# A change to a kernel

A Trainium2 kernel in Tile for eight cores. Each change is traced through the code before it is run; then its result is given, and at the end why.

## The inputs

From the reference program:

~~~python
kernel_name = 'mk_sandwich_d1_jaxref_r8_52352d'
~~~

The reference program's inputs, by name, type and shape, before any split over the cores:

~~~text
L0_attn_x: bfloat16 [8, 512, 256]
L0_attn_wq: bfloat16 [256, 2048]
L0_attn_bq: bfloat16 [2048]
L0_attn_wkv: bfloat16 [256, 1024]
L0_attn_bkv: bfloat16 [1024]
L0_attn_wo: bfloat16 [2048, 256]
L0_ffn_gate_w: bfloat16 [64, 256]
L0_ffn_w_gate: bfloat16 [64, 256, 176]
L0_ffn_w_up: bfloat16 [64, 256, 176]
L0_ffn_w_down: bfloat16 [64, 176, 256]
L0_ffn_sh_gate: bfloat16 [352, 256]
L0_ffn_sh_up: bfloat16 [352, 256]
L0_ffn_sh_down: bfloat16 [256, 352]
~~~

## The kernel

This version passes the check below.

~~~python
import math
import numpy as np
import ml_dtypes
import concourse.bass as bass
import concourse.tile as tile
from concourse import mybir
A = mybir.AluOpType
AF = mybir.ActivationFunctionType
BF = mybir.dt.bfloat16
F16 = mybir.dt.float16
F32 = mybir.dt.float32
U32 = mybir.dt.uint32
I32 = mybir.dt.int32
RG = [list(range(8))]
EPS = 1e-5
NH, NG, D, E, T = 16, 4, 128, 256, 512
SC = 1.0 / math.sqrt(128.0)
def input_shard_spec():
    s8 = ("core_a", "core_b", "hbm")
    return {
        "L0_attn_x": (s8, None, None),
        "L0_ffn_w_gate": (s8, None, None),
        "L0_ffn_w_up": (s8, None, None),
        "L0_ffn_w_down": (s8, None, None),
    }
def _consts():
    p = np.arange(128)
    pos = np.arange(T, dtype=np.float32)[:, None]
    i = np.arange(0, D, 2, dtype=np.float32)
    inv = np.exp(-(np.log(np.float32(10000.0)) * i / D)).astype(np.float32)
    ang = pos * inv
    pe = np.zeros((T, D), np.float32)
    pe[:, 0::2] = np.sin(ang)
    pe[:, 1::2] = np.cos(ang)
    f32 = np.zeros((128, 512 + 128 + 2), np.float32)
    f32[:, 0:512] = pe.T
    f32[:, 512:640] = np.arange(128)[None, :]
    f32[:, 640] = p % 64
    bf = np.zeros((128, 128 * 4 + 512 + 8), np.float32)
    bf[:, 0:128] = np.eye(128)
    bf[:, 128:256] = (p[:, None] <= p[None, :])
    e, tl = p % 8, p // 8
    bf[:, 256:384] = (e[:, None] == e[None, :]) & (tl[:, None] < tl[None, :])
    bf[:, 384:512] = (e[:, None] == e[None, :])
    se, sc = np.arange(512) // 64, np.arange(512) % 64
    bf[:, 512:1024] = np.where(e[:, None] == se[None, :], sc[None, :], -1)
    for q in range(2):
        a = tl + 16 * q
        bf[:, 1024 + 4 * q:1028 + 4 * q] = np.stack([(a % 4) * 8 + a // 4, 0 * a + 1, (a % 4) * 128, (a // 4) * 16], 1)
    f16 = np.concatenate([np.eye(128, dtype=np.float16), np.tile(np.arange(1, 1025, dtype=np.float16)[None, :], (128, 1))], 1)
    rk = np.repeat((-512.0 * np.arange(8, dtype=np.float32))[:, None], 128, 1)
    return f32, bf.astype(ml_dtypes.bfloat16), f16, rk
def kernel(tc, ins, outs):
    nc = tc.nc
    out = outs[0]
    x = ins["L0_attn_x"]
    cf, cb, c16, crk = _consts()
    d_cf = nc.inline_tensor(cf, name="c_f32")
    d_cb = nc.inline_tensor(cb, name="c_bf")
    d_c16 = nc.inline_tensor(c16, name="c_f16")
    d_crk = nc.inline_tensor(crk, name="c_rk")
    h_all = nc.dram_tensor("h_all", (4096, 256), F16)
    pid = nc.sync.partition_id()
    from contextlib import ExitStack
    with ExitStack() as st:
        cp = st.enter_context(tc.sbuf_pool(name="const", bufs=1))
        wk = st.enter_context(tc.sbuf_pool(name="work", bufs=1))
        ast = ExitStack()
        rot = st.enter_context(tc.sbuf_pool(name="rot", bufs=3))
        mo = st.enter_context(tc.sbuf_pool(name="moe", bufs=1))
        at = ast.enter_context(tc.sbuf_pool(name="attn", bufs=1))
        art = ast.enter_context(tc.sbuf_pool(name="attnrot", bufs=3))
        nc.scalar.preload_act_table_set("natural_log_exp_and_others")
        epst = cp.tile([128, 1], F32, name="epst")
        nc.vector.memset(epst[:], EPS)
        shf = cp.tile([128, 1], F32, name="shf")
        nc.vector.memset(shf[:], -4.0)
        x_sb = cp.tile([128, 4, E], BF, name="x_sb")
        c16_sb = cp.tile([128, 1152], F16, name="c16_sb")
        wkv = cp.tile([128, 2, 1024], BF, name="wkv")
        wq = cp.tile([128, 2, 2048], BF, name="wq")
        peT_t = cp.tile([128, 512], F32, name="peT_t")
        b24 = cp.tile([24, 128], BF, name="b24")
        bv = cp.tile([128, 4, 128], BF, name="bv")
        wo = cp.tile([128, 16, 256], BF, name="wo")
        cb_sb = cp.tile([128, cb.shape[1]], BF, name="cb_sb")
        cf_sb = cp.tile([128, 130], F32, name="cf_sb")
        def ldq(eng, g):
            eng.dma_start(out=wq[:, :, g * 512:(g + 1) * 512], in_=ins["L0_attn_wq"][:, g * 512:(g + 1) * 512].rearrange("(k p) n -> p k n", p=128))
        xr = x[0].rearrange("(a p) f -> p a f", p=128)
        nc.sync.dma_start(out=x_sb[:, 0:2, :], in_=xr[:, 0:2, :])
        nc.scalar.dma_start(out=x_sb[:, 2:4, :], in_=xr[:, 2:4, :])
        nc.sync.dma_start(out=c16_sb[:, 0:128], in_=d_c16[:, 0:128])
        nc.scalar.dma_start(out=b24[0:16, :], in_=ins["L0_attn_bq"].rearrange("(h p) -> h p", p=128))
        nc.scalar.dma_start(out=b24[16:24, :], in_=ins["L0_attn_bkv"].rearrange("(h p) -> h p", p=128))
        nc.sync.dma_start(out=wkv[:], in_=ins["L0_attn_wkv"].rearrange("(k p) n -> p k n", p=128))
        nc.scalar.dma_start(out=peT_t[:], in_=d_cf[:, 0:512])
        ldq(nc.sync, 0)
        nc.scalar.dma_start(out=bv[:], in_=ins["L0_attn_bkv"].rearrange("(g c d) -> c g d", g=4, c=2)[1].partition_broadcast(128))
        ldq(nc.sync, 1)
        ldq(nc.sync, 2)
        nc.sync.dma_start(out=wo[:], in_=ins["L0_attn_wo"].rearrange("(h p) n -> p h n", p=128))
        ldq(nc.sync, 3)
        gw_r = cp.tile([64, 256], BF, name="gw_r")
        nc.sync.dma_start(out=gw_r[:], in_=ins["L0_ffn_gate_w"][:, :])
        nc.sync.dma_start(out=c16_sb[:, 128:1152], in_=d_c16[:, 128:1152])
        nc.sync.dma_start(out=cb_sb[:], in_=d_cb[:, :])
        nc.sync.dma_start(out=cf_sb[:], in_=d_cf[:, 512:642])
        shg_r = cp.tile([88, 2, 4, 256], BF, name="shg_r")
        nc.sync.dma_start(out=shg_r[:, 0], in_=ins["L0_ffn_sh_gate"].rearrange("(k p) n -> p k n", p=88))
        nc.sync.dma_start(out=shg_r[:, 1], in_=ins["L0_ffn_sh_up"].rearrange("(k p) n -> p k n", p=88))
        shd_r = cp.tile([128, 2, 352], BF, name="shd_r")
        nc.sync.dma_start(out=shd_r[:], in_=ins["L0_ffn_sh_down"].rearrange("(k p) n -> p k n", p=128))
        rk_sb = cp.tile([128, 1], F32, name="rk_sb")
        nc.sync.dma_start(out=rk_sb[:], in_=d_crk[bass.ds(pid, 1), :].rearrange("a p -> p a"), allow_slow_non_contiguous=True)
        wg = cp.tile([128, 8, 2, 176], BF, name="wg")
        nc.sync.dma_start(out=wg[:], in_=ins["L0_ffn_w_gate"].rearrange("e (p k) f -> p e k f", p=128))
        wu = cp.tile([128, 8, 2, 176], BF, name="wu")
        nc.sync.dma_start(out=wu[:], in_=ins["L0_ffn_w_up"].rearrange("e (p k) f -> p e k f", p=128))
        wd = cp.tile([88, 8, 2, 256], BF, name="wd")
        nc.sync.dma_start(out=wd[:], in_=ins["L0_ffn_w_down"].rearrange("e (k p) f -> p e k f", p=88))
        ident = cb_sb[:, 0:128]
        idb = cp.tile([24, 24], BF, name="idb")
        id16 = c16_sb[:, 0:128]
        triu = cb_sb[:, 128:256]
        lst = cb_sb[:, 256:384]
        eqm = cb_sb[:, 384:512]
        cmt = cb_sb[:, 512:1024]
        peT = peT_t[:]
        iota1 = c16_sb[:, 128:1152]
        iota = cf_sb[:, 0:128]
        cvec = cf_sb[:, 128:129]
        bq = cp.tile([128, 24], F32, name="bq")
        ones = cp.tile([128, 128], BF, name="ones")
        nc.gpsimd.memset(ones[:], 1.0)
        onesb = cp.tile([128, 1], BF, name="onesb")
        nc.vector.memset(onesb[:], 1.0)
        zer = cp.tile([128, 512], BF, name="zer")
        nc.gpsimd.memset(zer[:], 0.0)
        def lnstat(src, tag):
            s6 = rot.tile([128, 6], F32, name="s6", tag="s6")
            mv = rot.tile([128, 2], F32, name="mv", tag="mv" + tag)
            lv = rot.tile([128, 1], F32, name="lv", tag="lv")
            rs = rot.tile([128, 1], F32, name="rs", tag="rs" + tag)
            nc.vector.bn_stats(s6[:], src)
            nc.vector.bn_aggr(mv[:], s6[:])
            nc.scalar.activation(out=lv[:], in_=mv[:, 1:2], func=AF.Ln, bias=epst[:])
            nc.scalar.activation(out=rs[:], in_=lv[:], func=AF.Exp, scale=-0.5)
            return mv[:, 0:1], rs[:]
        xnT = at.tile([128, 2, T], F16, name="xnT")
        QT = at.tile([128, NH, T], F16, name="QT")
        KT = at.tile([128, NG, T], F16, name="KT")
        V = at.tile([128, 4, NG, 132], F16, name="V")
        recs = wk.tile([128, 4, NH], F32, name="recs")
        x1 = wk.tile([128, 4, E], F32, name="x1")
        hb = wk.tile([128, 4, E], F16, name="hb")
        hT = wk.tile([128, 2, T], F16, name="hT")
        gwT = cp.tile([128, 2, 64], BF, name="gwT")
        shgT = cp.tile([128, 2, 2, 352], BF, name="shgT")
        shdT = cp.tile([88, 4, 256], BF, name="shdT")
        wsend = wk.tile([128, 8, 4, 8], BF, name="wsend")
        nc.gpsimd.memset(V[:, :, :, 128:129], 1.0)
        with ExitStack() as ps:
            pS = ps.enter_context(tc.psum_pool(name="pS", bufs=3))
            pM = ps.enter_context(tc.psum_pool(name="pM", bufs=3))
            pW = ps.enter_context(tc.psum_pool(name="pW", bufs=2))
            xn = at.tile([128, 4, E], F16, name="xn")
            for t in range(4):
                m_, r_ = lnstat(x_sb[:, t, :], "1")
                nc.vector.tensor_scalar(out=xn[:, t, :], in0=x_sb[:, t, :], scalar1=m_, scalar2=r_, op0=A.subtract, op1=A.mult)
            nc.vector.tensor_copy(idb[:], id16[0:24, 0:24])
            bp = pM.tile([128, 24], BF, name="bp", tag="m")
            nc.tensor.transpose(bp[:], b24[:], idb[:])
            nc.vector.tensor_copy(bq[:], bp[:])
            for k in range(2):
                tp = pM.tile([128, T], F16, name="tp", tag="m")
                for t in range(4):
                    nc.tensor.transpose(tp[:, t * 128:(t + 1) * 128], xn[:, t, k * 128:(k + 1) * 128], id16)
                nc.scalar.copy(xnT[:, k, :], tp[:])
            def proj(dst, w, c0, bcol):
                q = pM.tile([128, T], F32, name="q", tag="m")
                for k in range(2):
                    nc.tensor.matmul(q[:], lhsT=w[:, k, c0:c0 + 128], rhs=xnT[:, k, :], start=(k == 0), stop=(k == 1))
                nc.vector.scalar_tensor_tensor(out=dst, in0=q[:], scalar=bq[:, bcol:bcol + 1], in1=peT, op0=A.add, op1=A.add)
            def vproj(t):
                q = pM.tile([128, T], F32, name="q", tag="m")
                for k in range(2):
                    nc.tensor.matmul(q[:].rearrange("p (g d) -> p g d", g=4), lhsT=xnT[:, k, t * 128:(t + 1) * 128], rhs=wkv[:, k, :].rearrange("p (g c d) -> p g c d", g=4, c=2)[:, :, 1, :], start=(k == 0), stop=(k == 1))
                nc.vector.tensor_tensor(out=V[:, t, :, 0:128], in0=q[:].rearrange("p (g d) -> p g d", g=4), in1=bv[:], op=A.add)
            def qk(g):
                proj(KT[:, g, :], wkv, g * 256, 16 + 2 * g)
                for u in range(4):
                    proj(QT[:, 4 * g + u, :], wq, (4 * g + u) * 128, 4 * g + u)
            PT, OS = {}, {}
            def scores(i, g):
                P = art.tile([128, 4, 4, 128], F16, name="P", tag="P")
                PT[(i, g)] = P
                for j in [i] + list(range(i)):
                    sp = pS.tile([128, 4, 128], F32, name="s", tag="s")
                    nc.tensor.matmul(sp[:], lhsT=KT[:, g, j * 128:(j + 1) * 128], rhs=QT[:, 4 * g:4 * g + 4, i * 128:(i + 1) * 128], start=True, stop=True)
                    nc.scalar.activation(out=P[:, j], in_=sp[:], func=AF.Exp, scale=SC, bias=shf[:])
                    if j == i:
                        nc.gpsimd.affine_select(out=P[:, j], in_=P[:, j], pattern=[[0, 4], [1, 128]], compare_op=A.is_ge, fill=0.0, base=0, channel_multiplier=-1)
            def pv(i, g):
                P = PT.pop((i, g))
                Osb = art.tile([128, 4, D], F16, name="Osb", tag="Osb")
                OS[(i, g)] = Osb
                for v in range(2):
                    o = pM.tile([128, 2, 132], F32, name="o", tag="m")
                    for w in range(2):
                        u = 2 * v + w
                        for n, j in enumerate(list(range(i)) + [i]):
                            nc.tensor.matmul(o[:, w, 0:129], lhsT=P[:, j, u, :], rhs=V[:, j, g, 0:129], start=(n == 0), stop=(n == i))
                    rc = recs[:, i, 4 * g + 2 * v:4 * g + 2 * v + 2]
                    nc.vector.reciprocal(rc, o[:, :, 128])
                    if i < 2 and v == 1:
                        for w in range(2):
                            nc.scalar.activation(out=Osb[:, 2 + w, :], in_=o[:, w, 0:128], func=AF.Copy, scale=rc[:, w:w + 1])
                    else:
                        nc.vector.tensor_tensor(out=Osb[:, 2 * v:2 * v + 2, :], in0=o[:, :, 0:128], in1=rc.unsqueeze(2).to_broadcast([128, 2, 128]), op=A.mult)
            AC = {}
            OTS = {}
            def otr(i, g):
                Osb = OS.pop((i, g))
                OT = art.tile([128, 4, 128], F16, name="OT", tag="OT")
                tp = pM.tile([128, 4, 128], F16, name="tp2", tag="m")
                for u in range(4):
                    nc.tensor.transpose(tp[:, u, :], Osb[:, u, :], id16)
                if i < 2:
                    nc.scalar.copy(OT[:], tp[:])
                else:
                    nc.vector.tensor_copy(OT[:], tp[:])
                OTS[(i, g)] = OT
            def omm(i, g):
                OT = OTS.pop((i, g))
                if g == 0:
                    AC[i] = pW.tile([128, 256], F32, name="acc", tag="acc")
                for u in range(4):
                    h = 4 * g + u
                    nc.tensor.matmul(AC[i][:], lhsT=OT[:, u, :], rhs=wo[:, h, :], start=(h == 0), stop=(h == NH - 1))
            def wprep():
                tp = pM.tile([128, 2, 64], BF, name="tg", tag="m")
                for k in range(2):
                    nc.tensor.transpose(tp[:, k, :], gw_r[:, k * 128:(k + 1) * 128], ident[0:64, 0:64])
                nc.vector.tensor_copy(gwT[:], tp[:])
                for a in range(2):
                    for k in range(2):
                        tp = pM.tile([128, 352], BF, name="tg", tag="m")
                        for f in range(4):
                            nc.tensor.transpose(tp[:, f * 88:(f + 1) * 88], shg_r[:, a, f, k * 128:(k + 1) * 128], ident[0:88, 0:88])
                        nc.vector.tensor_copy(shgT[:, a, k, :], tp[:])
                for f2 in range(2):
                    tp = pM.tile([88, 2, 256], BF, name="tg", tag="m")
                    for f in range(2):
                        for k in range(2):
                            ff = f2 * 2 + f
                            nc.tensor.transpose(tp[:, f, k * 128:(k + 1) * 128], shd_r[:, k, ff * 88:(ff + 1) * 88], ident)
                    nc.vector.tensor_copy(shdT[:, f2 * 2:f2 * 2 + 2, :], tp[:])
            def post_a(i, acc):
                m_, r_ = lnstat(acc[:], "2")
                x1p = rot.tile([128, E], F32, name="x1p", tag="x1p")
                nc.vector.scalar_tensor_tensor(out=x1p[:], in0=acc[:], scalar=r_, in1=x_sb[:, i, :], op0=A.mult, op1=A.add)
                mr = rot.tile([128, 1], F32, name="mr", tag="mr")
                m2, r2_ = lnstat(x1p[:], "3")
                nc.vector.tensor_scalar(out=hb[:, i, :], in0=x1p[:], scalar1=m2, scalar2=r2_, op0=A.subtract, op1=A.mult)
                nc.vector.tensor_tensor(out=mr[:], in0=m_, in1=r_, op=A.mult)
                nc.gpsimd.tensor_scalar(out=x1[:, i, :], in0=x1p[:], scalar1=mr[:], scalar2=None, op0=A.subtract)
            def post_b(i):
                tp = pM.tile([128, 2, 128], F16, name="tp3", tag="m")
                for k in range(2):
                    nc.tensor.transpose(tp[:, k, :], hb[:, i, k * 128:(k + 1) * 128], id16)
                nc.scalar.copy(hT[:, :, i * 128:(i + 1) * 128], tp[:])
                lg = pM.tile([128, 64], F32, name="lg", tag="m")
                for k in range(2):
                    nc.tensor.matmul(lg[:], lhsT=hT[:, k, i * 128:(i + 1) * 128], rhs=gwT[:, k, :], start=(k == 0), stop=(k == 1))
                top8 = rot.tile([128, 8], F32, name="top8", tag="top8")
                nmx = rot.tile([128, 1], F32, name="nmx", tag="nmx")
                pr_ = rot.tile([128, 64], F32, name="pr_", tag="pr_")
                sm = rot.tile([128, 1], F32, name="sm", tag="sm")
                nc.vector.max(top8[:], lg[:])
                nc.vector.tensor_scalar(out=nmx[:], in0=top8[:, 0:1], scalar1=-1.0, scalar2=None, op0=A.mult)
                nc.scalar.activation(out=pr_[:], in_=lg[:], func=AF.Exp, bias=nmx[:], accum_out=sm[:])
                rsm = rot.tile([128, 1], F32, name="rsm", tag="rsm")
                nc.vector.reciprocal(rsm[:], sm[:])
                nc.vector.tensor_scalar(out=pr_[:], in0=pr_[:], scalar1=rsm[:], scalar2=1e-30, op0=A.mult, op1=A.max)
                nc.vector.scalar_tensor_tensor(out=wsend[:, :, i, :], in0=lg[:].rearrange("p (s e) -> p s e", s=8), scalar=top8[:, 5:6], in1=pr_[:].rearrange("p (s e) -> p s e", s=8), op0=A.is_ge, op1=A.mult)
            units = []
            for g in range(4):
                units += [(0, g), (1, g)]
            units += [(2, g) for g in range(4)] + [(3, g) for g in range(4)]
            qk(0)
            vproj(0)
            scores(0, 0)
            vproj(1)
            for n, (i, g) in enumerate(units):
                if n + 1 < 16:
                    scores(*units[n + 1])
                if n > 0:
                    otr(*units[n - 1])
                pv(i, g)
                if i == 0 and g < 3:
                    qk(g + 1)
                if (i, g) in ((0, 3), (1, 3)):
                    vproj(2 + i)
                if n > 0:
                    omm(*units[n - 1])
                if (i, g) == (1, 3):
                    post_a(0, AC.pop(0))
                if (i, g) == (2, 0):
                    post_a(1, AC.pop(1))
                    wprep()
                if (i, g) == (2, 1):
                    post_b(0)
                if (i, g) == (2, 2):
                    post_b(1)
                if (i, g) == (3, 0):
                    post_a(2, AC.pop(2))
                if (i, g) == (3, 2):
                    post_b(2)
            otr(3, 3)
            omm(3, 3)
            ok1 = wk.tile([128, 64], F32, name="ok1")
            ok2 = wk.tile([128, 64], F32, name="ok2")
            okc = wk.tile([128, 1], F32, name="okc")
            okb = wk.tile([128, 1], BF, name="okb")
            flag = wk.tile([1, 1], I32, name="flag")
            rf = recs[:].rearrange("p a h -> p (a h)")
            nc.vector.tensor_scalar(out=ok1[:], in0=rf, scalar1=2e-8, scalar2=None, op0=A.is_ge)
            nc.vector.scalar_tensor_tensor(out=ok2[:], in0=rf, scalar=20.0, in1=ok1[:], op0=A.is_le, op1=A.mult, accum_out=okc[:])
            nc.vector.tensor_copy(okb[:], okc[:])
            fp = pM.tile([1, 1], F32, name="fp", tag="m")
            nc.tensor.matmul(fp[:], lhsT=okb[:], rhs=onesb[:], start=True, stop=True)
            nc.vector.tensor_scalar(out=flag[:], in0=fp[:], scalar1=8192.0, scalar2=None, op0=A.not_equal)
            def exact(i):
                n = i + 1
                acc = AC[3]
                nc.tensor.matmul(acc[:], lhsT=zer[:, 0:128], rhs=zer[:, 0:256], start=True, stop=False, skip_group_check=True)
                with tc.For_i(0, 4) as g, tc.For_i(0, 4) as u:
                    sp = pS.tile([128, 4, 128], F32, name="s", tag="s")
                    nc.tensor.matmul(sp[:, 0:n, :], lhsT=QT[:, bass.ds(g * 4 + u, 1), i * 128:(i + 1) * 128].rearrange("p a t -> p (a t)"), rhs=KT[:, bass.ds(g, 1), 0:n * 128].rearrange("p a (j s) -> p (a j) s", s=128), start=True, stop=True)
                    sc = art.tile([128, 4, 128], F32, name="sc", tag="sc", bufs=2)
                    nc.scalar.activation(out=sc[:, 0:n, :], in_=sp[:, 0:n, :], func=AF.Copy, scale=SC)
                    nc.gpsimd.affine_select(out=sc[:, i], in_=sc[:, i], pattern=[[-1, 128]], compare_op=A.is_ge, fill=-3e38, base=0, channel_multiplier=1)
                    nm = rot.tile([128, 1], F32, name="nm", tag="nm")
                    dn = rot.tile([128, 1], F32, name="dn", tag="dn")
                    nc.vector.tensor_reduce(out=nm[:], in_=sc[:, 0:n, :], axis=mybir.AxisListType.XY, op=A.max, negate=True)
                    nc.scalar.activation(out=sc[:, 0:n, :], in_=sc[:, 0:n, :], func=AF.Exp, bias=nm[:], accum_out=dn[:])
                    nc.vector.reciprocal(dn[:], dn[:])
                    P = art.tile([128, 4, 128], F16, name="Pn", tag="Osb")
                    nc.vector.tensor_scalar(out=P[:, 0:n, :], in0=sc[:, 0:n, :], scalar1=dn[:], scalar2=None, op0=A.mult)
                    tp = pM.tile([128, 4, 128], F16, name="tp4", tag="m")
                    for j in range(n):
                        nc.tensor.transpose(tp[:, j, :], P[:, j, :], id16)
                    PTn = art.tile([128, 4, 128], F16, name="PTn", tag="OT")
                    nc.vector.tensor_copy(PTn[:, 0:n, :], tp[:, 0:n, :])
                    ot = pM.tile([128, 128], F32, name="ot", tag="m")
                    for j in range(n):
                        nc.tensor.matmul(ot[:], lhsT=V[:, j, bass.ds(g, 1), 0:128].rearrange("p a d -> p (a d)"), rhs=PTn[:, j, :], start=(j == 0), stop=(j == i))
                    OTn = art.tile([128, 128], F16, name="OTn", tag="OTn", bufs=2)
                    nc.scalar.copy(OTn[:], ot[:])
                    nc.tensor.matmul(acc[:], lhsT=OTn[:], rhs=wo[:, bass.ds(g * 4 + u, 1), :].rearrange("p a d -> p (a d)"), start=False, stop=False, skip_group_check=True)
            fv = nc.values_load(flag[0:1, 0:1], min_val=0, max_val=1)
            with tc.If(fv != 0, preferred_fallthrough_block=False):
                for i in range(4):
                    exact(i)
                    if i < 3:
                        post_a(i, AC[3])
                        post_b(i)
            def send_h(t):
                with tc.collective(replica_groups=RG, shared_outs=[h_all[t * 1024:(t + 1) * 1024, :]], sems=1, stream="h%d" % t) as cc:
                    (r1,) = cc.sems
                    inc = cc.remote_dma_broadcast_einops(h_all[t * 1024:(t + 1) * 1024, :], hb[:, t, :], remote_sem=r1, repeat="R p f -> S (R p) f")
                    cc.wait_inc(r1, inc, acquire=[h_all[t * 1024:(t + 1) * 1024, :]])
            for t in range(3):
                send_h(t)
            post_a(3, AC.pop(3))
            send_h(3)
            post_b(3)
        ast.close()
        mo2 = st.enter_context(tc.sbuf_pool(name="moe2", bufs=1, reuse_waits="tile"))
        wr = wk.tile([128, 256], BF, name="wr")
        with tc.collective(replica_groups=RG, shared_outs=[wr[:]], sems=1, stream="w") as cc:
            (r2,) = cc.sems
            inc = cc.remote_dma_broadcast_einops(wr[:].rearrange("p (r c) -> p r c", r=8), wsend[:].rearrange("p s t e -> p s (t e)"), remote_sem=r2, rearrange="R p S c -> S p R c")
            cc.wait_inc(r2, inc, acquire=[wr[:]])
        wdone = wk.tile([128, 1], BF, name="wdone")
        wmark = nc.gpsimd.tensor_copy(wdone[:], wsend[:, 0, 3, 0:1])
        x1c = mo.tile([128, 4, E], F32, name="x1c")
        with tc.issue_after(wmark.ins):
            with tc.collective(replica_groups=RG, shared_outs=[x1c[:]], sems=1, stream="x") as cc:
                (r6,) = cc.sems
                inc = cc.remote_dma_broadcast_einops(x1c[:], x1[:], remote_sem=r6, rearrange="R (q S) t f -> S (R q) t f")
                cc.wait_inc(r6, inc, acquire=[x1c[:]])
        hc = mo.tile([128, 4, E], F16, name="hc")
        hv = h_all.rearrange("(t r q c) f -> c t r q f", r=8, t=4, q=16)
        for t in range(4):
            nc.sync.dma_start(out=hc[:, t, :], in_=hv[bass.ds(pid, 1), t])
        with ExitStack() as ps:
            ET = mybir.EngineType
            ps.enter_context(tc.manual_schedule(engines={ET.PE, ET.DVE, ET.Activation}))
            pM = ps.enter_context(tc.psum_pool(name="qM", bufs=5))
            pY = ps.enter_context(tc.psum_pool(name="qY", bufs=1))
            y01 = [pY.tile([128, 256], F32, name="yacc%d" % a) for a in range(2)]
            y23 = pY.tile([128, 2, 256], F32, name="yacc23")
            yacc = [y01[0][:], y01[1][:], y23[:, 0, :], y23[:, 1, :]]
            actT = mo.tile([88, 4, T], BF, name="actT")
            hcT = mo.tile([128, 2, T], F16, name="hcT")
            SG = {}
            def hcprep():
                for t in range(4):
                    tp = pM.tile([128, 2, 128], F16, name="tp5", tag="m")
                    for k in range(2):
                        nc.tensor.transpose(tp[:, k, :], hc[:, t, k * 128:(k + 1) * 128], id16)
                    nc.scalar.copy(hcT[:, :, t * 128:(t + 1) * 128], tp[:])
            def sgup(f):
                pp = []
                for a in range(2):
                    q = pM.tile([88, T], F32, name="sg", tag="m")
                    for k in range(2):
                        nc.tensor.matmul(q[:], lhsT=shgT[:, a, k, f * 88:(f + 1) * 88], rhs=hcT[:, k, :], start=(k == 0), stop=(k == 1))
                    pp.append(q)
                sg = rot.tile([88, T], F32, name="sgs", tag="sgs", bufs=4)
                nc.scalar.activation(out=sg[:], in_=pp[0][:], func=AF.Silu)
                SG[f] = (sg, pp[1])
            def sgmul(f):
                sg, u = SG.pop(f)
                nc.vector.tensor_tensor(out=actT[:, f, :], in0=sg[:], in1=u[:], op=A.mult)
            def sgdown():
                nc.tensor.matmul(y23[:].rearrange("p a f -> p (a f)"), lhsT=zer[:, 0:128], rhs=zer[:], start=True, stop=False, skip_group_check=True)
                for t in range(4):
                    for f in range(4):
                        nc.tensor.matmul(yacc[t], lhsT=actT[:, f, t * 128:(t + 1) * 128], rhs=shdT[:, f, :], start=(f == 0 and t < 2), stop=False, skip_group_check=True)
            m = wk.tile([128, 256], BF, name="m")
            nc.vector.tensor_scalar(out=m[:], in0=wr[:], scalar1=0.0, scalar2=None, op0=A.is_gt)
            cps = pM.tile([128, 2, 128], F32, name="cps", tag="m")
            wps = pM.tile([128, 2, 128], F32, name="wps", tag="m")
            for q in range(2):
                nc.tensor.matmul(cps[:, q, :], lhsT=m[:, q * 128:(q + 1) * 128], rhs=triu, start=True, stop=True)
            for q in range(2):
                nc.tensor.matmul(wps[:, q, :], lhsT=wr[:, q * 128:(q + 1) * 128], rhs=ident, start=True, stop=True)
            tbl = wk.tile([128, 2, 262], BF, name="tbl")
            cn2 = wk.tile([128, 2, 1], BF, name="cn2")
            nc.vector.tensor_copy(cn2[:], cps[:, :, 127:128])
            nc.scalar.copy(tbl[:, :, 0:128], cps[:])
            nc.scalar.copy(tbl[:, :, 134:262], wps[:])
            ppx = pM.tile([128, 2], F32, name="ppx", tag="m")
            nc.tensor.matmul(ppx[:, 0:1], lhsT=lst, rhs=cn2[:, 0, :], start=True, stop=True)
            nc.tensor.matmul(ppx[:, 1:2], lhsT=eqm, rhs=cn2[:, 0, :], start=True, stop=False)
            nc.tensor.matmul(ppx[:, 1:2], lhsT=lst, rhs=cn2[:, 1, :], start=False, stop=True)
            nc.vector.tensor_copy(tbl[:, :, 129:133], cb_sb[:, 1024:1032].rearrange("p (q c) -> p q c", q=2))
            nc.vector.memset(tbl[:, :, 133:134], 0.0)
            pex = wk.tile([128, 2, 1], F32, name="pex")
            pin = wk.tile([128, 2, 1], F32, name="pin")
            nc.vector.tensor_copy(pex[:, :, 0], ppx[:])
            hs = wk.tile([128, 2, 512], BF, name="hs")
            lt = wk.tile([128, 2, 512], BF, name="lt")
            hcprep()
            def mklt(q, c):
                nc.vector.tensor_scalar(out=lt[:, q, c:c + 256], in0=cmt[:, c:c + 256], scalar1=pex[:, q, :], scalar2=None, op0=A.is_ge)
            def mkhs(q, c):
                nc.vector.scalar_tensor_tensor(out=hs[:, q, c:c + 256], in0=cmt[:, c:c + 256], scalar=pin[:, q, :], in1=lt[:, q, c:c + 256], op0=A.is_lt, op1=A.mult)
            nc.vector.tensor_tensor(out=pin[:], in0=pex[:], in1=cn2[:], op=A.add)
            mklt(0, 0)
            mklt(1, 0)
            nc.vector.tensor_scalar(out=tbl[:, :, 128:129], in0=pex[:], scalar1=200.0, scalar2=None, op0=A.min)
            mkhs(0, 0)
            mkhs(1, 0)
            mklt(0, 256)
            mklt(1, 256)
            cnt = wk.tile([128, 4], F32, name="cnt")
            wsl = wk.tile([128, 4], F32, name="wsl")
            tok = wk.tile([128, 4], F32, name="tok")
            aux = wk.tile([128, 4, 4], F32, name="aux")
            toku = wk.tile([128, 4], U32, name="toku")
            xg = wk.tile([128, 4, 256], F16, name="xg")
            rr = wk.tile([128, 4], F32, name="rr")
            GP = {}
            def gat(s):
                gp = pM.tile([128, 262], F32, name="gp", tag="m")
                GP[s] = gp
                for q in range(2):
                    nc.tensor.matmul(gp[:], lhsT=hs[:, q, s * 128:(s + 1) * 128], rhs=tbl[:, q, :], start=(q == 0), stop=(q == 1))
            def ir(s):
                nc.vector.tensor_tensor(out=rr[:, s:s + 1], in0=cvec, in1=GP[s][:, 128:129], op=A.subtract)
            def ic(s):
                jk = rot.tile([128, 128], BF, name="jk", tag="jk")
                nc.vector.tensor_scalar(out=jk[:], in0=GP[s][:, 0:128], scalar1=rr[:, s:s + 1], scalar2=0.0, op0=A.is_le, op1=A.add, accum_out=cnt[:, s:s + 1])
            def it(s):
                nc.vector.scalar_tensor_tensor(out=tok[:, s:s + 1], in0=GP[s][:, 129:130], scalar=128.0, in1=cnt[:, s:s + 1], op0=A.mult, op1=A.add)
            def iu(s):
                nc.vector.tensor_copy(toku[:, s:s + 1], tok[:, s:s + 1])
                return nc.gpsimd.indirect_dma_start(out=xg[:, s, :], out_offset=None, in_=h_all[:, :], in_offset=bass.IndirectOffsetOnAxis(ap=toku[:, s:s + 1], axis=0))
            gat(0)
            gat(1)
            ir(0)
            ic(0)
            ir(1)
            it(0)
            ic(1)
            iu(0)
            mkhs(0, 256)
            it(1)
            mkhs(1, 256)
            iu(1)
            gat(2)
            gat(3)
            ir(2)
            ic(2)
            ir(3)
            it(2)
            ic(3)
            iu(2)
            it(3)
            for s in range(4):
                nc.scalar.copy(aux[:, s, :], GP[s][:, 129:133])
            lastg = iu(3)
            for s in range(4):
                jk2 = rot.tile([128, 128], F32, name="jk2", tag="jk2")
                nc.vector.scalar_tensor_tensor(out=jk2[:], in0=iota, scalar=cnt[:, s:s + 1], in1=GP[s][:, 134:262], op0=A.is_equal, op1=A.mult, accum_out=wsl[:, s:s + 1])
            dst = wk.tile([128, 4], F32, name="dst")
            qv = wk.tile([128, 4], F32, name="qv")
            lamp = wk.tile([128, 4, 2], BF, name="lamp")
            oh = wk.tile([128, 4, 8], BF, name="oh")
            ohr = wk.tile([128, 4, 8], F32, name="ohr")
            rk1 = wk.tile([128, 4], F32, name="rk1")
            zz = wk.tile([128, 4], F32, name="zz")
            qi = wk.tile([128, 4], F32, name="qi")
            ov = wk.tile([128, 4], F32, name="ov")
            ovs = wk.tile([128, 1], F32, name="ovs")
            ovb = wk.tile([128, 1], BF, name="ovb")
            val = aux[:, :, 1]
            dstu = wk.tile([128, 4], U32, name="dstu")
            nc.vector.tensor_scalar(out=dstu[:], in0=toku[:], scalar1=7, scalar2=None, op0=A.bitwise_and)
            nc.vector.tensor_copy(dst[:], dstu[:])
            nc.vector.tensor_tensor(out=oh[:], in0=dst[:].unsqueeze(2).to_broadcast([128, 4, 8]), in1=iota[:, 0:8].unsqueeze(1).to_broadcast([128, 4, 8]), op=A.is_equal)
            nc.vector.tensor_tensor(out=oh[:], in0=oh[:], in1=val.unsqueeze(2).to_broadcast([128, 4, 8]), op=A.mult)
            sgup(0)
            sgmul(0)
            rps = pM.tile([128, 4, 8], F32, name="rps", tag="m")
            nc.tensor.matmul(rps[:], lhsT=triu, rhs=oh[:], start=True, stop=False, skip_group_check=True)
            for a in range(1, 4):
                nc.tensor.matmul(rps[:, a:4, :], lhsT=ones[:], rhs=oh[:, 0:4 - a, :], start=False, stop=(a == 3), skip_group_check=True)
            nc.vector.tensor_tensor(out=qv[:], in0=cnt[:], in1=dst[:], op=A.subtract)
            nc.vector.tensor_scalar(out=lamp[:, :, 1], in0=qv[:], scalar1=0.125, scalar2=1.0, op0=A.mult, op1=A.add)
            nc.vector.tensor_tensor(out=lamp[:, :, 0], in0=aux[:, :, 2], in1=aux[:, :, 3], op=A.add)
            sgup(1)
            sgmul(1)
            nc.vector.tensor_tensor(out=ohr[:], in0=oh[:], in1=rps[:], op=A.mult)
            nc.vector.tensor_reduce(out=rk1[:], in_=ohr[:], axis=mybir.AxisListType.X, op=A.add)
            nc.vector.scalar_tensor_tensor(out=zz[:], in0=rk1[:], scalar=128.5, in1=val, op0=A.is_lt, op1=A.mult)
            nc.vector.scalar_tensor_tensor(out=qi[:], in0=dst[:], scalar=128.0, in1=rk1[:], op0=A.mult, op1=A.add)
            nc.vector.tensor_tensor(out=qi[:], in0=qi[:], in1=zz[:], op=A.mult)
            sel = mo.tile([128, 4, 1024], BF, name="sel")
            def mksel(s):
                nc.vector.tensor_scalar(out=sel[:, s, :], in0=iota1, scalar1=qi[:, s:s + 1], scalar2=None, op0=A.is_equal)
            nc.vector.scalar_tensor_tensor(out=ov[:], in0=val, scalar=1.0, in1=zz[:], op0=A.mult, op1=A.subtract, accum_out=ovs[:])
            nc.vector.tensor_copy(ovb[:], ovs[:])
            mksel(0)
            mksel(1)
            sgup(2)
            sgmul(2)
            mksel(2)
            mksel(3)
            sgup(3)
            sgmul(3)
            bT = wk.tile([128, 2, 512], F16, name="bT")
            for k in range(2):
                tp = pM.tile([128, 512], F16, name="tp", tag="m")
                for s in range(4):
                    nc.tensor.transpose(tp[:, s * 128:(s + 1) * 128], xg[:, s, :].rearrange("p (q k) -> p k q", k=2)[:, k, :], id16)
                (nc.vector.tensor_copy if k == 0 else nc.scalar.copy)(bT[:, k, :], tp[:])
            ga = wk.tile([88, 2, 8, 64], BF, name="ga")
            EG = {}
            def egup(f):
                pp = []
                for w in (wg, wu):
                    q = pM.tile([88, 8, 64], F32, name="eg", tag="m")
                    for e in range(8):
                        for k in range(2):
                            nc.tensor.matmul(q[:, e, :], lhsT=w[:, e, k, f * 88:(f + 1) * 88], rhs=bT[:, k, e * 64:(e + 1) * 64], start=(k == 0), stop=(k == 1))
                    pp.append(q)
                sg = rot.tile([88, 8, 64], F32, name="egs", tag="sgs", bufs=4)
                nc.scalar.activation(out=sg[:], in_=pp[0][:], func=AF.Silu)
                EG[f] = (sg, pp[1])
            def egmul(f):
                sg, u = EG[f]
                nc.vector.tensor_tensor(out=ga[:, f], in0=sg[:], in1=u[:], op=A.mult)
            egup(0)
            egup(1)
            lp = pM.tile([128, 9, 2], F32, name="lp", tag="m")
            nc.tensor.matmul(lp[:, 8, 0:1], lhsT=ones[:], rhs=ovb[:], start=True, stop=True)
            for d in range(8):
                for s in range(4):
                    nc.tensor.matmul(lp[:, d, :], lhsT=sel[:, s, d * 128:(d + 1) * 128], rhs=lamp[:, s, :], start=(s == 0), stop=(s == 3))
            lsend = wk.tile([128, 8, 4], BF, name="lsend")
            lrecv = wk.tile([128, 8, 4], BF, name="lrecv")
            nc.vector.tensor_copy(lsend[:, :, 0:2], lp[:, 0:8, :])
            nc.vector.tensor_copy(lsend[:, :, 2:4], lp[:, 8:9, 0:1].to_broadcast([128, 8, 2]))
            with tc.collective(replica_groups=RG, shared_outs=[lrecv[:]], sems=1, stream="t") as cc:
                (r3,) = cc.sems
                with tc.issue_after(lastg.ins):
                    inc = cc.remote_dma_broadcast_einops(lrecv[:], lsend[:], remote_sem=r3, rearrange="R p S c -> S p R c")
                cc.wait_inc(r3, inc, acquire=[lrecv[:]])
            hcT = mo.tile([128, 2, T], F16, name="hcT")
            egmul(0)
            egmul(1)
            lam = wk.tile([128, 8], F32, name="lam")
            ovr = wk.tile([1, 1], F32, name="ovr")
            oflag = wk.tile([1, 1], I32, name="oflag")
            C = mo.tile([128, 8, 512], BF, name="C")
            def mkC():
                nc.vector.tensor_tensor(out=lam[:], in0=lrecv[:, :, 0], in1=lrecv[:, :, 1], op=A.add)
                nc.vector.tensor_reduce(out=ovr[:], in_=lrecv[0:1, :, 2], axis=mybir.AxisListType.X, op=A.add)
                nc.vector.tensor_scalar(out=oflag[:], in0=ovr[:], scalar1=0.0, scalar2=None, op0=A.is_gt)
                for j in range(8):
                    nc.vector.tensor_scalar(out=C[:, j, :], in0=iota1[:, 0:512], scalar1=lam[:, j:j + 1], scalar2=None, op0=A.is_equal)
            sq = rot.tile([88, 1], F32, name="sq", tag="sq")
            nc.scalar.activation(out=sq[:], in_=EG[1][0][:, 7, 0:1], func=AF.Sqrt, scale=0.0)
            dsend = wk.tile([128, 4, 256], BF, name="dsend")
            for s in range(4):
                q = pM.tile([128, 256], F32, name="ed", tag="m")
                for u in range(2):
                    e = 2 * s + u
                    for f in range(2):
                        nc.tensor.matmul(q[u * 64:(u + 1) * 64, :], lhsT=ga[:, f, e, :], rhs=wd[:, e, f, :], start=(f == 0), stop=(f == 1))
                if s % 2 == 0:
                    nc.vector.tensor_scalar(out=dsend[:, s, :], in0=q[:], scalar1=wsl[:, s:s + 1], scalar2=None, op0=A.mult)
                else:
                    nc.scalar.activation(out=dsend[:, s, :], in_=q[:], func=AF.Copy, scale=wsl[:, s:s + 1])
            mkC()
            psend = mo.tile([128, 8, 256], BF, name="psend")
            precv = mo.tile([128, 8, 256], BF, name="precv")
            for d in range(8):
                q = pM.tile([128, 256], F32, name="pk", tag="m")
                for s in range(4):
                    nc.tensor.matmul(q[:], lhsT=sel[:, s, d * 128:(d + 1) * 128], rhs=dsend[:, s, :], start=(s == 0), stop=(s == 3))
                (nc.vector.tensor_copy if d % 2 == 0 else nc.scalar.copy)(psend[:, d, :], q[:])
            with tc.collective(replica_groups=RG, shared_outs=[precv[:]], sems=1, stream="p") as cc:
                (r8,) = cc.sems
                inc = cc.remote_dma_broadcast_einops(precv[:], psend[:], remote_sem=r8, rearrange="R p S c -> S p R c")
                cc.wait_inc(r8, inc, acquire=[precv[:]])
            sgdown()
            fv2 = nc.values_load(oflag[0:1, 0:1], min_val=0, max_val=1)
            with tc.If(fv2 != 0, preferred_fallthrough_block=False):
                code = wk.tile([128, 4], F32, name="code")
                cder = wk.tile([128, 8, 4], F32, name="cder")
                dall = mo2.tile([128, 4, 8, 256], BF, name="dall")
                Cf = mo2.tile([128, 8, 512], BF, name="Cf")
                nc.vector.scalar_tensor_tensor(out=code[:], in0=qv[:], scalar=0.125, in1=aux[:, :, 2], op0=A.mult, op1=A.add)
                nc.vector.tensor_tensor(out=code[:], in0=code[:], in1=aux[:, :, 3], op=A.add)
                nc.vector.scalar_tensor_tensor(out=code[:], in0=dst[:], scalar=512.0, in1=code[:], op0=A.mult, op1=A.add)
                nc.vector.scalar_tensor_tensor(out=code[:], in0=code[:], scalar=1.0, in1=ov[:], op0=A.add, op1=A.mult)
                with tc.collective(replica_groups=RG, shared_outs=[cder[:]], sems=1, stream="t") as cc:
                    (r7,) = cc.sems
                    inc = cc.remote_dma_broadcast_einops(cder[:], code[:], remote_sem=r7, repeat="R p s -> S p R s")
                    cc.wait_inc(r7, inc, acquire=[cder[:]])
                nc.vector.tensor_scalar(out=cder[:], in0=cder[:], scalar1=rk_sb[:], scalar2=None, op0=A.add)
                for s in range(4):
                    with tc.collective(replica_groups=RG, shared_outs=[dall[:, s]], sems=1, stream="d") as cc:
                        (r4,) = cc.sems
                        inc = cc.remote_dma_broadcast_einops(dall[:, s], dsend[:, s, :], remote_sem=r4, repeat="R p c -> S p R c")
                        cc.wait_inc(r4, inc, acquire=[dall[:, s]])
                with tc.For_i(0, 4) as s:
                    for j in range(8):
                        nc.vector.tensor_scalar(out=Cf[:, j, :], in0=iota1[:, 0:512], scalar1=cder[:, j, bass.ds(s, 1)], scalar2=None, op0=A.is_equal)
                    for j in range(8):
                        for t in range(4):
                            nc.tensor.matmul(yacc[t], lhsT=Cf[:, j, t * 128:(t + 1) * 128], rhs=dall[:, bass.ds(s, 1), j, :].rearrange("p a c -> p (a c)"), start=False, stop=False, skip_group_check=True)
            for t in range(4):
                for j in range(8):
                    nc.tensor.matmul(yacc[t], lhsT=C[:, j, t * 128:(t + 1) * 128], rhs=precv[:, j, :], start=False, stop=(j == 7), skip_group_check=True)
            fin = wk.tile([128, 4, E], BF, name="fin")
            fall = mo2.tile([128, 4, 8, E], BF, name="fall")
            MV, RS = {}, {}
            def t_stat(t):
                s6 = rot.tile([128, 6], F32, name="s6", tag="s6")
                mv = rot.tile([128, 2], F32, name="mv", tag="mv4", bufs=4)
                sd = rot.tile([128, 1], F32, name="sd", tag="sd")
                nc.vector.bn_stats(s6[:], yacc[t])
                nc.vector.bn_aggr(mv[:], s6[:])
                nc.scalar.activation(out=sd[:], in_=mv[:, 1:2], func=AF.Sqrt, bias=epst[:])
                MV[t] = (mv, sd)
            def t_norm(t):
                mv, sd = MV[t]
                rs = rot.tile([128, 1], F32, name="rs", tag="rs4", bufs=4)
                nmr = rot.tile([128, 1], F32, name="nmr", tag="nmr", bufs=4)
                tmp = rot.tile([128, E], F32, name="tmp", tag="tmp")
                nc.vector.reciprocal(rs[:], sd[:])
                nc.vector.scalar_tensor_tensor(out=nmr[:], in0=mv[:, 0:1], scalar=-1.0, in1=rs[:], op0=A.mult, op1=A.mult)
                nc.scalar.activation(out=tmp[:], in_=yacc[t], func=AF.Identity, scale=rs[:], bias=nmr[:])
                RS[t] = tmp
            def t_out(t):
                nc.vector.tensor_tensor(out=fin[:, t, :], in0=RS[t][:], in1=x1c[:, t, :], op=A.add)
                with tc.collective(replica_groups=RG, shared_outs=[fall[:, t]], sems=1, stream="f%d" % t) as cc:
                    (r5,) = cc.sems
                    inc = cc.remote_dma_broadcast_einops(fall[:, t], fin[:, t, :], remote_sem=r5, repeat="R p c -> S p R c")
                    cc.wait_inc(r5, inc, acquire=[fall[:, t]])
                nc.sync.dma_start(out=out.rearrange("b (t q s) f -> t b q (s f)", t=4, q=16)[t], in_=fall[:, t].rearrange("p s f -> p (s f)"))
            t_stat(0)
            t_stat(1)
            t_norm(0)
            t_stat(2)
            t_norm(1)
            t_out(0)
            t_stat(3)
            t_norm(2)
            t_out(1)
            t_norm(3)
            t_out(2)
            t_out(3)
~~~

## The check

Each version is built for the chip and then run in the instruction-level simulator with its race detector on. The run must end, and the outputs must be finite and agree with the reference within bounds. A version can fail by a data race, a semaphore race, a deadlock, NaN or inf, wrong values, a read of memory that it has not written, or a refusal by the build. The simulator fills memory that was never written with NaN and refuses most reads of bytes that still belong to an earlier tile. Tile gives a tile its slot at its first write; tiles of one tag take their slots in the order in which the code first writes them, while other ready work may be reordered; a deadlock over slots is found when the kernel is built.

## Change 1, to the kernel above

~~~diff
--- before.py
+++ after.py
@@ -3,7 +3,7 @@
 import ml_dtypes
 import concourse.bass as bass
 import concourse.tile as tile
-from concourse import mybir
+from concourse import libnrt, mybir
 A = mybir.AluOpType
 AF = mybir.ActivationFunctionType
 BF = mybir.dt.bfloat16
@@ -691,20 +691,28 @@
                 RS[t] = tmp
             def t_out(t):
                 nc.vector.tensor_tensor(out=fin[:, t, :], in0=RS[t][:], in1=x1c[:, t, :], op=A.add)
-                with tc.collective(replica_groups=RG, shared_outs=[fall[:, t]], sems=1, stream="f%d" % t) as cc:
-                    (r5,) = cc.sems
-                    inc = cc.remote_dma_broadcast_einops(fall[:, t], fin[:, t, :], remote_sem=r5, repeat="R p c -> S p R c")
-                    cc.wait_inc(r5, inc, acquire=[fall[:, t]])
-                nc.sync.dma_start(out=out.rearrange("b (t q s) f -> t b q (s f)", t=4, q=16)[t], in_=fall[:, t].rearrange("p s f -> p (s f)"))
             t_stat(0)
+            t_norm(0)
             t_stat(1)
-            t_norm(0)
+            t_out(0)
+            t_norm(1)
+            t_out(1)
             t_stat(2)
-            t_norm(1)
-            t_out(0)
             t_stat(3)
             t_norm(2)
-            t_out(1)
             t_norm(3)
             t_out(2)
             t_out(3)
+            with tc.collective(replica_groups=RG, shared_outs=[fall[:]], sems=4, stream="f") as cc:
+                for arm in tc.SwitchCoreId([mybir.EngineType.Pool]):
+                    base = arm.logical - arm.logical % 8
+                    phys = [libnrt.logical_to_physical_core_id(base + r, arm.node_id_4) for r in range(8)]
+                    me = int(arm) % 128
+                    for t in range(4):
+                        cc.remote_dma(fall[:, t, arm.logical % 8, :], fin[:, t, :], remote_sem=cc.sems[t], pid=phys[0] % 8, routing_id=arm.pa.rid, dma_engine_mask=libnrt.get_dma_mask_from_physical(me, phys[0]))
+                    if arm.logical % 8 == 0:
+                        total = sum(libnrt.get_dma_mask_from_physical(p, phys[0]).bit_count() for p in phys)
+                        for t in range(4):
+                            cc.wait_inc(cc.sems[t], total, acquire=[fall[:, t]])
+            for t in range(4):
+                nc.sync.dma_start(out=out.rearrange("b (t q s) f -> t b q (s f)", t=4, q=16)[t], in_=fall[:, t].rearrange("p s f -> p (s f)"))
~~~

### Trace

1. The diff, in order.
   - The import adds `libnrt`.
   - `t_out` loses its collective (streams `f0` to `f3`, semaphore `r5`, the broadcast of `fin[:, t, :]` into `fall[:, t]`) and its output DMA. It keeps only the add into `fin`.
   - The calls become stat0, norm0, stat1, out0, norm1, out1, stat2, stat3, norm2, norm3, out2, out3. This touches `yacc`, the `rot` tags `s6`, `mv4`, `sd`, `rs4`, `nmr` and `tmp`, and `fin`.
   - One new collective `f` has `shared_outs=[fall[:]]` and four semaphores. A Pool switch over core ids sends with `remote_dma` and waits in one arm family only.
   - Four `nc.sync.dma_start` calls from `fall` to `out` follow the collective, on every core.

2. Can the new call order starve a `rot` tag?
   - `tmp` inherits `bufs=3` and is first written by norm0, norm1, norm2 and norm3. The fourth needs the slot of tile 0, whose last reader is the add in `t_out(0)`.
   - On VectorE that add precedes the reciprocal of norm3, and it needs only the ScalarE output of norm0 and `x1c`. The slot is therefore free before norm3 needs it.
   - `sd` has three slots. Tile 3 is written by stat3 and needs tile 0, last read by `nc.vector.reciprocal(rs[:], sd[:])` in norm0, which is earlier.
   - `mv4`, `rs4` and `nmr` have `bufs=4` for four tiles. `s6` goes from `bn_stats` to `bn_aggr` on one engine. No cycle arises.

3. Do the reordered reads collide in PSUM?
   - `y01[0]` and `y01[1]` are separate tiles, so each has its own bank.
   - `y23` holds t=2 and t=3 in one 2 KiB bank (2 x 256 x 4 bytes). The order is VectorE stat2, VectorE stat3, ScalarE norm2, ScalarE norm3.
   - The Trainium skill's PSUM page says that even two readers on different engines collide within one bank and quadrant. Here ScalarE norm2 uses `rs` and `nmr`, which VectorE computes after stat3 in its written order, so the ScalarE reads of that bank follow both VectorE reads. The last VectorE work, out2 and out3, reads SBUF only.
   - For t=0 and t=1 the banks differ. The bank question closes on the `rs[:]` and `nmr[:]` operands.

4. Is the source of the sends complete? `fin[:, t, :]` is written by the add in `t_out(t)` for t=0 to 3, all ahead of the collective in the code. The `remote_dma` reads `fin[:, t, :]`, shape [128, 256] BF16. The destination `fall[:, t, arm.logical % 8, :]` is also [128, 256] BF16. Both are SBUF operands of a DMA, which is legal, and the dtypes agree.

5. Where do the sends land?
   - `phys` is the list of physical ids for ranks 0 to 7 of the group, and `pid=phys[0] % 8` is fixed in the t loop.
   - Rank 0, t=0: writes `fall[:, 0, 0, :]` on rank 0, with `sems[0]`.
   - Rank 3, t=1: writes `fall[:, 1, 3, :]` on rank 0, with `sems[1]`.
   - Rank 7, t=3: writes `fall[:, 3, 7, :]` on rank 0, with `sems[3]`.
   - So 32 blocks arrive on rank 0, each exactly once, and they cover its `fall`. No send has rank 1 to 7 as destination. The removed call had `repeat="R p c -> S p R c"`, which gave every destination S a copy.

6. Do the increments match the waits on rank 0? Semaphore t is raised by eight sends, one per rank, each with `dma_engine_mask=libnrt.get_dma_mask_from_physical(me, phys[0])`. The wait is for the sum of `bit_count()` of those masks over `phys`. With one increment per engine in the mask, the total is met only once all eight sends have landed. The per-engine counting of this call is not printed, but the expression is consistent with it. Each t has its own semaphore, so different t cannot fill each other's count. Whether the collective makes senders wait until rank 0's `fall` is free lies in unprinted lines.

7. Does a non-root rank hang? Its arm issues four sends and skips the block under `if arm.logical % 8 == 0`. It waits on no data semaphore of its own, so the missing increments there block nothing. It then proceeds.

8. What do the output DMAs read on ranks 1 to 7?
   - `nc.sync.dma_start(... in_=fall[:, t]...)` stands outside the switch and runs on all eight cores.
   - Every writer of `fall` in the kernel is the one `remote_dma` line. Step 5 shows that it writes rank 0 only. No memset or copy touches `fall`.
   - On rank 1, t=0, the DMA therefore reads 128 partitions x 8 x 256 BF16, 4 KiB per partition, with no producer. The same holds for t=1 to 3 and for ranks 2 to 7.
   - `shared_outs=[fall[:]]` declares the tile as the collective's output, so Tile gives it a slot and orders the read. It does not put bytes there.

9. What is in those bytes?
   - `fall` comes from `moe2`, opened after `ast.close()` with `reuse_waits="tile"`. It therefore takes space that `attn` and `attnrot` held. There `QT` alone is 16 x 512 x 2 = 16 KiB per partition, followed by `KT`, `V`, three `P` tiles of 4 KiB and more.
   - `moe2` has `dall` at 16 KiB, `Cf` at 8 KiB and `fall` at 16 KiB, 40 KiB in all. That falls largely inside the region that attention released.
   - The bytes on ranks 1 to 7 are thus leftovers of attention tiles, or NaN fill where nothing was ever written. The simulator refuses the first. The second is a read of memory that the kernel has not written, which the check lists as a failure too.

10. Could the non-root outputs be irrelevant? The earlier version gave each core the full result, and the printed check does not restrict itself to rank 0's output. Even if only rank 0's `out` were compared, the read itself on ranks 1 to 7 is still executed. This leaves some room for a pass, but no printed line closes the question.

11. Weighing. Scheduling, slots, PSUM order, block indices and rank 0's counts hold. The fault met on every schedule is the read of `fall` on ranks 1 to 7, which no transfer writes and whose space belonged to attention tiles. The forecast is a refused read of unwritten or stale tile data. NaN in `out` is the second possibility, if the fill is carried through, and a pass follows only if those ranks are ignored altogether.

Verdict before the run: it reads memory that it has not written, or goes out of bounds (chance of passing: 24 in 100).

### Result

The version read memory that it had not written, or went out of bounds.

~~~text
concourse.bass_interp.WorkerFailure: Worker process crashed during simulation: 2 (exit code 1), 3 (exit code 1), 4 (exit code 1), 6 (exit code 1), 7 (exit code 1)
Worker 2 raised RuntimeError: Attempt to read data for sbuf tensor fall_2122 (id: 305) accessed memory that's potentially conflicting with
- V_171 (line 153, id: 33)
- xn_190 (line 167, id: 42)
(The other workers' errors are in this exception's `raised`, and on stderr.)
~~~

## Trying a fix

Steps 8 and 9 found it: the output DMAs read fall on ranks whose fall receives nothing. Worker 2's fall_2122 (id 305) still shows V_171 (id 33) and xn_190 (id 42). Each rank writes out from its own fall; sends only to phys[0] cannot supply the eight blocks on the other ranks.

~~~diff
--- before.py
+++ after.py
@@ -710,9 +710,9 @@
                     me = int(arm) % 128
                     for t in range(4):
-                        cc.remote_dma(fall[:, t, arm.logical % 8, :], fin[:, t, :], remote_sem=cc.sems[t], pid=phys[0] % 8, routing_id=arm.pa.rid, dma_engine_mask=libnrt.get_dma_mask_from_physical(me, phys[0]))
-                    if arm.logical % 8 == 0:
-                        total = sum(libnrt.get_dma_mask_from_physical(p, phys[0]).bit_count() for p in phys)
-                        for t in range(4):
-                            cc.wait_inc(cc.sems[t], total, acquire=[fall[:, t]])
+                        for dp in phys:
+                            cc.remote_dma(fall[:, t, arm.logical % 8, :], fin[:, t, :], remote_sem=cc.sems[t], pid=dp % 8, routing_id=arm.pa.rid, dma_engine_mask=libnrt.get_dma_mask_from_physical(me, dp))
+                    total = sum(libnrt.get_dma_mask_from_physical(p, phys[arm.logical % 8]).bit_count() for p in phys)
+                    for t in range(4):
+                        cc.wait_inc(cc.sems[t], total, acquire=[fall[:, t]])
             for t in range(4):
                 nc.sync.dma_start(out=out.rearrange("b (t q s) f -> t b q (s f)", t=4, q=16)[t], in_=fall[:, t].rearrange("p s f -> p (s f)"))
~~~

Every rank now receives eight blocks per t, and its output read waits for the masks summed over its eight senders. Each send goes to a distinct rank and block, so no bytes are written twice. The new risk is the 32 sends per core: routing or engine masks for destinations other than phys[0] were never exercised, and a count above the increments that arrive would hang. The regular form makes a pass likely. Chance of passing: 77 in 100.

The patched version passed the check.

The run confirms that 32 sends per core, eight for each `t`, and totals summed per receiver end without a race, a hang or wrong values; it was not run on a chip. The patch cures the fault: each rank's output reads have a producer and a wait. It gives up delivery to rank 0 alone, a large part of the change, but keeps the new order, the single collective and the explicit sends.

## Why change 1 failed

The rule that decides is the check's: most reads of bytes that still belong to an earlier tile are refused, and the read of these output DMAs was. `shared_outs=[fall[:]]` names the tile but stores nothing in it, and `fall` reuses space of the attention pool.

The wait does not protect that read. `cc.wait_inc` only declares a count, for which this core's later reads of `fall[:, t]` wait. The arms of ranks 1 to 7 announce none, so the join after the switch pads their semaphores up to the largest total, and their output DMAs go ahead with nothing delivered. Before the change, the broadcast with `repeat="R p c -> S p R c"` gave every core its eight blocks, and each core's read waited for their count.

On a chip (not run) the failing version would, by the code, store leftover bytes on those ranks, while rank 0's data would be unaffected.

The trace in hindsight. The forecast was right. Step 8 decided it, and the message settles step 9's choice between leftovers and NaN fill for worker 2. The message lists workers 2, 3, 4, 6 and 7; it prints nothing on how workers 1, 5 and 8 ended. Step 7 is right that no rank hangs, but its reason is false beyond the arm: the output DMAs after the join do wait for the largest total of any arm, and they pass because the join pads the count on ranks 1 to 7. Step 10 is wrong that no printed line closes its question, since the check lists a read of unwritten memory as a failure on its own, and the read alone stopped the run. Step 6 rested on unprinted lines for the increment per engine and for senders waiting until rank 0's `fall` is free. The failure tests neither; the patched version uses the same count expression for every receiver, and its pass is consistent with both.

To carry over. When a broadcast to all cores is replaced by sends to one root, check every later read of the destination tile that still runs on the other cores, and find what writes those bytes there.
